# A change to a kernel

A Trainium2 kernel in raw Bass. Each change is traced through the code before it is run; then its result is given, and at the end why.

## The inputs

From the reference program:

~~~python
kernel_name = 'mk_gnn_preln_d2_gnn_r8_d3d61d'
~~~

The reference program's inputs, by name, type and shape:

~~~text
x: float32 [1250, 1024]
src: int32 [20000]
dst: int32 [20000]
edge_weight: float32 [20000]
L0_gnn_wenc: float32 [500, 1024]
L0_gnn_benc: float32 [500]
L0_gnn_wdec: float32 [1024, 500]
L0_gnn_bdec: float32 [1024]
L0_gnn_conv_weight: float32 [500, 500]
L0_gnn_lin_weight: float32 [500, 500]
L1_gnn_W: float32 [1024, 1024]
L1_gnn_b: float32 [1024]
~~~

## The kernel

This version passes the check below. Parts that the changes do not touch are left out, as marked.

~~~python
from contextlib import ExitStack
import concourse.bass as bass
from concourse import mybir
ALU = mybir.AluOpType
ACT = mybir.ActivationFunctionType
AX = mybir.AxisListType.X
F32 = mybir.dt.float32
F32R = mybir.dt.float32r
F16 = mybir.dt.float16
BF16 = mybir.dt.bfloat16
I32 = mybir.dt.int32
U32 = mybir.dt.uint32
NODES, D, F, EDGES = 1250, 1024, 500, 20000
P = 128
T = 10
KD = D // P
KF = 4
FP = KF * P
B = 2 * P
NB = 5
S = 500
NS = 3
W = 25
NW = NODES // W
WS = S // W
WC = W * T
SUB = 5
SD = W // SUB
KC = SD * T
ROWS = NODES // SD
EP = 125
RG = ROWS // EP
ALIGN = 16
ROW = 128
HC = EDGES // ALIGN // EP
CH = EDGES // EP
RING = 3
UNITS = 4
STG = 4
XBANKS = 6
LATE = 2
XRING = 6
WPARTS = 3
LAG = 3
SIGS = 4
FIRST = 6
ZRING = 9
AHEAD = 2
HSCALE = 1024.0
MAGIC = 12582912.0
EPS = 1e-5
KEY, SLO, W1, W2, W3 = range(5)
QS = ((0, 4), (4, 8), (8, 10))
W1_LOADS = 4
W1_CUTS = {(0, 0): (0, 1, 2, 3, 4), (0, 1): (5,), (0, 2): (6,), (0, 3): (7,)}
def tile_rows(t):
    return min(P, NODES - P * t)
def feat_rows(f):
    return min(P, F - P * f)
def block_cols(b):
    return min(B, NODES - B * b)
def agg_cols(n):
    return min(S, NODES - S * n)
def schedule():
    def turn(b):
        return [("t", b, q) for q in range(KD // 2)]
    def statistics(a, b):
        return [("stats", t) for t in range(a, b)] + [("scale", a, b)]
    def norms(b):
        return [("norm", 2 * b), ("norm", 2 * b + 1)]
    def encoder(b):
        return [("e", b, f) for f in range(KF)]
    def mix(*lists):
        return [s for _, _, s in sorted(((j + 0.5) / len(l), i, s) for i, l in enumerate(lists) for j, s in enumerate(l))]
    cut_we = [("cut", "we", k) for k in range(KD)]
    cut_wc = [("cut", "wc", k) for k in range(KF)]
    cut_wl = [("cut", "wl", k) for k in range(KF)]
    steps = [("stats", 0), ("starts",), ("stats", 1), ("scale", 0, 2)] + norms(0) + turn(0) + [("lo", *s) for s in turn(0)] + cut_we
    dense = encoder(0)[:2] + statistics(2, 4) + norms(1) + encoder(0)[2:] + turn(1) + [("edges",)]
    for b in range(1, NB - 1):
        dense += mix(statistics(2 * b + 2, 2 * b + 4) + norms(b + 1), encoder(b)[:2]) + turn(b + 1)
        if b == NB - 2:
            dense += [("load", "wc")]
        dense += encoder(b)[2:]
    dense += mix(encoder(NB - 1), cut_wc) + [("load", "wl")]
    dense += [("g", t) for t in range(5)] + mix(cut_wl, [("g", t) for t in range(5, T)]) + [("swl", 0, f) for f in range(KF)]
    cost = {"e": 1.1, "g": 2.0, "swl": 1.5}
    stream = [(0, ("hot", 0)), (0, ("hot", 1))]
    for w in range(NW):
        stream += [(w, ("win", w))]
        if w == WS + STG:
            stream += [(w, ("raw", 0))]
        if w + 2 < NW:
            stream += [(w, ("hot", w + 2))]
    begin = dense.index(("edges",)) + 1
    total, spent, late = sum(cost.get(s[0], 0.0) for s in dense[begin:]), 0.0, []
    for i, s in enumerate(dense + [("end",)]):
        while stream and i >= begin and (stream[0][0] * total <= spent * NW or s[0] == "end"):
            if stream[0][1] == ("hot", 0):
                steps += [("lo", *g) for g in late]
                late = []
            steps += [stream.pop(0)[1]]
            if len(late) > LAG:
                steps += [("lo", *late.pop(0))]
        if s[0] != "end":
            steps += [s]
            if i >= begin:
                spent += cost.get(s[0], 0.0)
        if s[0] in ("e", "g", "t", "edges"):
            late += [s]
        if len(late) > LAG:
            steps += [("lo", *late.pop(0))]
    steps += [("lo", *g) for g in late]
    turned = [("c", t, q) for t in range(T) for q in range(len(QS))]
    steps += [("general",)]
    for n in range(NS):
        if n:
            steps += [("swl", n, f) for f in range(KF)]
        units = [("unit", n, k) for k in range(T)]
        steps += units[:AHEAD]
        for k in range(T):
            steps += units[k + AHEAD:k + AHEAD + 1]
            if turned and (n == 0 and k > 1 or n == 1):
                steps += [turned.pop(0) for _ in range(2) if turned]
                if not turned:
                    steps += [("load", "wd")]
# ... lines 127 to 151 left out
def build(nc, x, edge_rows, heads_dst, nat_src, nat_dst, nat_w,
          wenc, benc, wdec, wconv, wlin, w1, b1, out):
    adj = nc.dram_tensor("adj_scratch", (P, NW, WC), F32).ap()
    rest = nc.dram_tensor("rest_scratch", (P, T, NODES), F16).ap()
    STEPS = schedule()
    banks_of, before_in_bank, accs, his, last, turns = {}, {}, {}, {}, {}, {}
    def bank_for(g, first, n):
        i = turns.get((first, n), 0)
        turns[first, n] = i + 1
        banks_of[g] = first + i % n
        before_in_bank[g] = last.get(banks_of[g])
        last[banks_of[g]] = g
    dense = (0, XBANKS)
# ... lines 165 to 171 left out
        elif s[0] in ("t", "e", "g", "z", "bias", "edges"):
            bank_for(s, *dense)
        elif s[0] in ("p", "o"):
# ... lines 175 to 183 left out
    with ExitStack() as ctx:
        base = (nc.sbuf_base + 31) // 32 * 32
        def at(name, shape, dt, off):
            n = 1
            for s in shape[1:]:
                n *= s
            assert base + off + n * (2 if dt in (F16, BF16) else 4) <= nc.sbuf_usable_end, name
            return nc.alloc_sbuf_tensor_at(name, shape, dt, offset=base + off)
        def sem(name):
            return ctx.enter_context(nc.semaphore(name))
        top = [0]
        def small(name, shape, dt):
            n = 1
            for s in shape[1:]:
                n *= s
            off = top[0]
            top[0] += (n * (2 if dt in (F16, BF16) else 4) + 31) // 32 * 32
            return at(name, shape, dt, off)
# ... lines 202 to 209 left out
        ident16 = small("ident16", [128, 128], F16)
        identb = small("identb", [128, 128], BF16)
        lane = small("lane", [128, 128], F32)
        pcol = small("pcol", [128, 1], F32)
# ... lines 214 to 216 left out
        stats = small("stats", [P, 2, 2, 6], F32)
        mv = small("mv", [P, T, 2], F32)
# ... lines 219 to 223 left out
        dis = small("dis", [P, T], F32)
# ... lines 225 to 227 left out
        csum = small("csum", [P, T], F32)
        cb = small("cb", [P, T], F32)
        minus_half = small("minus_half", [P, 2], F32)
        epsc = small("epsc", [P, 1], F32)
        wbase = small("wbase", [EP, RG], F32)
# ... lines 233 to 237 left out
        R_HT = (top[0] + 31) // 32 * 32
        R_C = R_HT + 40000
        R_H0T = R_HT + 65536 + 4 * B * ZRING
        R_STG = R_H0T + 32768
        R_RAW = R_STG + 4000 + SIGS * B * 4
        R_G = R_RAW + 20000
        R_OX = R_G + 40960
        R_X = R_OX + (RING * SUB * (256 + 8 * KC) + 31) // 32 * 32
        R_END = R_X + 4 * 4096
# ... lines 247 to 249 left out
        h0T = [[at(f"h0T{b}{i}", [P, KD, B], F32R, R_H0T + 16384 * b + 8192 * i) for i in range(2)] for b in range(2)]
# ... lines 251 to 254 left out
        we = [at(f"we{i}", [P, KD, F], F32R, R_G + 16000 * i) for i in range(2)]
        h0 = [at(f"h0_{i}", [P, D], F32, R_X + 4096 * i if i < 4 else R_G + 32768 + 4096 * (i - 4)) for i in range(XRING)]
        edges = at("edges", [EP, RG, 3, ROW], I32, R_RAW)
        er = [at(f"er{i}", [EP, RG, ROW], F32, R_RAW + 3072 + 1024 * i) for i in range(5)]
        fld = at("fld", [EP, 5, RG, ROW], BF16, R_RAW + 3072 + 1024 * 5)
# ... lines 260 to 262 left out
        before = at("before", [EP, HC, ROWS], F16, R_C)
        wc = [at(f"wc{i}", [P, KF, F], F32R, R_X + 8000 * i) for i in range(2)]
        g_ = [at(f"g{i}", [P, T, F], F32R, R_G + 20000 * i) for i in range(2)]
        wl = [at(f"wl{i}", [P, KF, F], F32R, R_H0T + 8000 * i) for i in range(2)]
        units = [at(f"unit{i}", [P, UNITS, S], F32R, R_H0T + 16384 + 8000 * i) for i in range(2)]
# ... lines 268 to 273 left out
        raw = at("raw", [P, WS, T, W], F32, R_RAW)
# ... lines 275 to 286 left out
        cut_of = {
            "we": (at("we_raw", [P, KD, F], F32, R_G + 16000), we),
            "wc": (at("wc_raw", [P, KF, F], F32, R_X + 8000), wc),
            "wl": (at("wl_raw", [P, KF, F], F32, R_H0T + 8000), wl),
            "wd": (at("wd_raw", [P, KF, D], F32, R_C), wd),
            "w1": (at("w1_raw", [P, KD, D], F32, R_HT + 32768), w1s),
        }
        bank = [ctx.enter_context(nc.psum_tensor(f"bank{i}", [128, 512], F32)) for i in range(8)]
# ... lines 295 to 297 left out
        rows_in = sem("rows_in")
# ... lines 299 to 302 left out
        we_in = [sem(f"we_in{i}") for i in range(2)]
# ... lines 304 to 309 left out
        iotas = sem("iotas")
        idents = sem("idents")
        vec = sem("vec")
# ... lines 313 to 326 left out
        acc_ready = sem("acc_ready")
# ... lines 328 to 330 left out
        cut_ready = {n: sem(f"{n}_ready") for n in ("we", "wc", "wl", "wd", "w1")}
        sig_ready = sem("sig_ready")
        mv_ready = sem("mv_ready")
        std_ready = sem("std_ready")
        var_ready = sem("var_ready")
        power_ready = sem("power_ready")
        deg_parts = sem("deg_parts")
        deg_sums = sem("deg_sums")
        dsq_ready = sem("dsq_ready")
        rstd_ready = sem("rstd_ready")
        relu_ready = sem("relu_ready")
        wl_used = sem("wl_used")
        unit_hi = sem("unit_hi")
# ... lines 344 to 361 left out
        def acc_done(eng, g):
            eng.wait_ge(acc_ready, accs[g] + 1)
        def hi_done(eng, g):
            eng.wait_ge(hi_ready, his[g] + 1)
        def read_done(eng, g):
            eng.wait_ge(bank_free, accs[g] + 1)
        def cut_done(eng, name, k):
            eng.wait_ge(cut_ready[name], k + 1)
        def cut_lo(eng, ops, s):
            raw_w, parts = cut_of[s[1]]
            eng.wait_ge(cut_hi, cuts[s] + 1)
            ops.tensor_tensor(parts[1][:, s[2], :], raw_w[:, s[2], :], parts[0][:, s[2], :].bitcast(F32),
                              ALU.subtract).then_inc(cut_ready[s[1]], 1)
        def loaded(eng, name, k):
            done = {"w1": w1_in[k * W1_LOADS // KD], "we": we_in[k * 2 // KD]}.get(name) or cut_in[name]
            eng.wait_ge(done, 16)
        def z_free(eng, b, k):
            i = b * KD + k - ZRING
            if i >= 0:
                acc_done(eng, ("o", 2 * (i // KD) + 1, 1))
        @block.sync
        def _(sp):
            def rows(a, t):
                return a[P * t:P * t + tile_rows(t), :]
            def load_raw(n, done):
                sp.dma_start(raw[:, 0:agg_cols(n) // W, :, :].rearrange("p w s d -> p w (s d)"),
                             adj[:, WS * n:WS * n + agg_cols(n) // W, :]).then_inc(done, 16)
            sp.dma_start(heads_i[:], heads_dst).then_inc(heads_in, 16)
            for t in range(XRING):
                sp.dma_start(h0[t][0:tile_rows(t), :], rows(x, t)).then_inc(x_in[t], 16)
                if t in (1, 3):
                    ks = slice(KD // 4 * (t - 1), KD // 4 * (t + 1))
                    sp.dma_start(cut_of["we"][0][:, ks, :], wenc.rearrange("(k p) f -> p k f", p=P)[:, ks, :]).then_inc(we_in[t // 2], 16)
            sp.dma_start(benc_c[:], benc).then_inc(benc_in, 16)
            for s in STEPS:
                if s[0] == "win":
                    w = s[1]
                    sp.wait_ge(stage_ready, w + 1)
                    sp.dma_start(adj[:, w, :], stage[:, w % STG, :]).then_inc(stage_out[w % STG], 16)
# ... lines 401 to 414 left out
                elif s[0] == "t" and s[2] == KD // 2 - 1:
                    acc_done(sp, s)
                    for t in range(2 * s[1] + XRING, min(2 * s[1] + XRING + 2, T)):
                        sp.dma_start(h0[t % XRING][0:tile_rows(t), :], rows(x, t)).then_inc(x_in[t], 16)
                elif s == ("load", "wc"):
                    acc_done(sp, ("t", NB - 1, KD // 2 - 1))
                    sp.dma_start(cut_of["wc"][0][:], wconv.rearrange("(k p) f -> p k f", p=P)).then_inc(cut_in["wc"], 16)
                elif s == ("load", "wl"):
                    acc_done(sp, ("e", NB - 1, KF - 1))
                    sp.dma_start(cut_of["wl"][0][:], wlin.rearrange("(k p) f -> p k f", p=P)).then_inc(cut_in["wl"], 16)
                elif s == ("load", "w1"):
                    acc_done(sp, ("p", T - 1, 1))
                    for i in range(W1_LOADS):
                        ks = slice(KD * i // W1_LOADS, KD * (i + 1) // W1_LOADS)
                        sp.dma_start(cut_of["w1"][0][:, ks, :],
                                     w1.rearrange("(k p) f -> p k f", p=P)[:, ks, :]).then_inc(w1_in[i], 16)
                elif s[0] == "raw":
                    n = s[1]
# ... lines 433 to 451 left out
                elif s[0] == "layer1":
                    read_done(sp, ("p", T - 1, 1))
                    m = sp.value_load(missed[0:1, 0:1], min_val=0, max_val=1)
                    with sp.If(m != 0):
                        for b in range(NB):
                            if b:
                                sp.wait_ge(rest_used, b)
                            sp.dma_start(a2_rest[:, :, 0:block_cols(b)], rest[:, :, B * b:B * b + block_cols(b)]).then_inc(rest_in, 16)
                            sp.wait_ge(rest_in, 16 * (b + 1))
                        acc_done(sp, ("bias",))
                        for b in range(NB):
                            if b:
                                acc_done(sp, ("z", b - 1, KD - 1))
                            sp.dma_start(a2_rest[:, :, 0:block_cols(b)], rest[:, :, B * b:B * b + block_cols(b)]).then_inc(rest_in, 16)
                            sp.wait_ge(rest_in, 16 * (NB + b + 1))
                    sp.wait_ge(stage_ready, NW)
                elif s[0] == "o":
# ... lines 469 to 479 left out
        def _(pool):
            def iota(o, pattern, first, step):
                nc.gpsimd.iota(o, pattern, base=first, channel_multiplier=step,
                               allow_small_or_imprecise_dtypes=True).then_inc(iotas, 1)
            iota(lane[:], [[1, 128]], 0, 0)
            iota(pcol[:], [[0, 1]], 0, 1)
            iota(firsts[:], [[SD, ROWS]], 0, 0)
            iota(wbase[:], [[-SD * EP, RG]], 0, -SD)
            iota(iota_s[:], [[1, 128]], 0, 0)
            iota(iota_k[:], [[1, WC]], 1, 0)
            nc.gpsimd.memset(epsc[:], EPS).then_inc(iotas, 1)
            nc.gpsimd.memset(ones[:], 1.0).then_inc(iotas, 1)
            nc.gpsimd.memset(ones16[:], 1.0).then_inc(iotas, 1)
            nc.gpsimd.memset(mv[:], 1.0).then_inc(iotas, 1)
            nc.gpsimd.memset(minus_half[:], -0.5).then_inc(iotas, 1)
            pool.wait_ge(iotas, 11)
            nc.gpsimd.memset(hT[0][96:128, KF - 1, :].bitcast(F32), 1.0).then_inc(bias_rows, 1)
            nc.gpsimd.memset(hT[1][96:128, KF - 1, :].bitcast(F32), 0.0).then_inc(bias_rows, 1)
            pool.wait_ge(bias_rows, 2)
            pool.wait_ge(starts_ready, 1)
            for j in range(RG):
                nc.gpsimd.indirect_dma_start(edges[:, j, :, :].rearrange("p f e -> p (f e)"), None, edge_rows,
                                             bass.IndirectOffsetOnAxis(ap=start[:, j:j + 1], axis=0)).then_inc(rows_in, 16)
            pool.wait_ge(iotas, 11)
            for s in STEPS:
                if s[0] == "scale":
                    t0, t1 = s[1:]
                    pool.wait_ge(var_ready, t0 // 2 + 1)
                    nc.gpsimd.tensor_tensor(std[:, t0:t1], dis[:, t0:t1], minus_half[:, 0:t1 - t0], ALU.pow).then_inc(power_ready, 1)
                elif s[0] == "general":
                    pool.wait_ge(missed_ready, 1)
                    m = pool.value_load(missed[0:1, 0:1], min_val=0, max_val=1)
                    with pool.If(m != 0):
                        pool.wait_ge(stage_ready, NW)
                        nc.gpsimd.memset(dacc[:], 0.0).then_inc(gen_deg, 1)
                        with pool.Fori(0, NW) as w:
                            pool.wait_ge(gen_deg, w + 1)
                            pool.wait_ge(gen_stage, 3 * w + 3)
                            nc.gpsimd.tensor_tensor(dacc[:], dacc[:], stage[:, 1, :], ALU.add).then_inc(gen_deg, 1)
                        pool.wait_ge(gen_deg, NW + 1)
                    pool.wait_ge(stage_ready, NW)
                elif s[0] == "o":
                    t = s[1]
                    n = tile_rows(t)
                    pool.wait_ge(bt_ready, t + 1)
                    pool.wait_ge(h1_ready, T)
                    nc.gpsimd.tensor_tensor(x1[t][0:n, :], x1[t][0:n, :], bt[0:n, :], ALU.add).then_inc(xo_ready, 1)
        @block.scalar
        def _(act):
            act.wait_ge(iotas, 11)
            for s in STEPS:
                if s[0] == "norm":
                    t = s[1]
                    n = tile_rows(t)
                    act.wait_ge(rstd_ready, t // 2 + 1)
                    nc.scalar.activation(h0[t % XRING][0:n, :], h0[t % XRING][0:n, :], ACT.Relu, bias=nbias[0:n, t:t + 1],
                                         scale=rstd[0:n, t:t + 1]).then_inc(relu_ready, 1)
                elif s[0] == "roots1":
                    t = s[1]
                    n = tile_rows(t)
                    act.wait_ge(mv_ready, T + t + 1)
                    nc.scalar.activation(std[0:n, t:t + 1], mv[0:n, t:t + 1, 1], ACT.Sqrt, bias=epsc[0:n, :]).then_inc(std_ready, 1)
                elif s[0] == "degrees":
                    act.wait_ge(deg_sums, 1)
                    nc.scalar.activation(dsq[:], deg[:], ACT.Sqrt).then_inc(dsq_ready, 1)
                elif s[0] == "cut":
                    raw_w, parts = cut_of[s[1]]
                    loaded(act, s[1], s[2])
                    if s[1:] == ("w1", 0):
                        act.wait_ge(h1_ready, T)
                    nc.scalar.copy(parts[0][:, s[2], :], raw_w[:, s[2], :]).then_inc(cut_hi, 1)
                elif s[0] == "t":
                    b, q = s[1:]
# ... lines 553 to 556 left out
                    nc.scalar.copy(h0T[b % 2][0][:, 2 * q:2 * q + 2, 0:n],
                                   bank[banks_of[s]][:, 0:2 * B].rearrange("p (k n) -> p k n", k=2)[:, :, 0:n]).then_inc(hi_ready, 1)
                elif s[0] == "e":
                    b, f = s[1:]
# ... lines 561 to 569 left out
                    nc.scalar.activation(sig[0:m, i, 0:n], bank[banks_of[s]][0:m, 0:n], ACT.Sigmoid,
                                         bias=benc_c[0:m, f:f + 1]).then_inc(sig_ready, 1)
                elif s[0] == "g":
                    t = s[1]
                    n = tile_rows(t)
                    acc_done(act, s)
                    nc.scalar.copy(g_[0][0:n, t, :], bank[banks_of[s]][0:n, 0:F]).then_inc(hi_ready, 1)
                elif s[0] == "edges":
                    act.wait_ge(cap_acc, 1)
                    for o, i, c in ((kkey[:], 0, 0), (skey[:], 0, ROWS), (wq[:, :, 0, :], 1, 0), (wq[:, :, 1, :], 1, ROWS)):
                        ins = nc.scalar.copy(o, wbank[i][:, c:c + ROWS].unsqueeze(2).broadcast_to([128, ROWS, 2]))
                    ins.then_inc(cols_ready, 1)
                elif s[0] == "win":
                    w = s[1]
                    act.wait_ge(pair_used, w + 1)
                    o = wbank[w % 2][:, 0:2 * WC].rearrange("p (i c s d) -> p c i s d", i=SUB, c=2, s=T)
                    nc.scalar.copy(cnt[:, :, W * w:W * w + W].rearrange("p s (i d) -> p i s d", i=SUB), o[:, 0]).then_inc(cnt_ready, 1)
                    if w >= STG:
                        act.wait_ge(stage_out[w % STG], 16 * (w // STG))
                    nc.scalar.copy(stage[:, w % STG, :].rearrange("p (s i d) -> p i s d", s=T, i=SUB), o[:, 1]).then_inc(stage_ready, 1)
                elif s[0] == "general":
                    act.wait_ge(missed_ready, 1)
                    m = act.value_load(missed[0:1, 0:1], min_val=0, max_val=1)
                    with act.If(m != 0):
# ... lines 594 to 596 left out
                        with act.Fori(0, NW) as w:
                            act.wait_ge(gen_used, CH * w + CH + 1)
                            act.wait_ge(gen_deg, w + 1)
                            nc.scalar.copy(stage[:, 0, :], wbank[0][:, WC:2 * WC]).then_inc(gen_stage, 1)
                            nc.scalar.copy(cnt[:, :, bass.ds(w * W, W)],
                                           wbank[0][:, 0:WC].rearrange("p (s d) -> p s d", d=W)).then_inc(gen_stage, 1)
                            nc.scalar.copy(stage[:, 1, :], wbank[0][:, 0:WC]).then_inc(gen_stage, 1)
                            act.wait_ge(gen_stage, 3 * w + 3)
                            act.dma_start(adj[:, bass.ds(w, 1), :], stage[:, 0:1, :]).then_inc(gen_out, 16)
                            act.wait_ge(gen_out, 16 * w + 16)
                        with act.Fori(0, NW) as w:
                            act.wait_ge(gen_rest, 2 * w + 2)
                            act.dma_start(rest[:, :, bass.ds(w * W, W)], rest16[1][:].rearrange("p (t d) -> p t d", d=W)).then_inc(gen_out, 16)
                            act.wait_ge(gen_out, 16 * NW + 16 * w + 16)
                        act.wait_ge(gen_rest, 2 * NW)
# ... lines 612 to 641 left out
                elif s[0] == "z":
                    b, k = s[1:]
                    acc_done(act, s)
                    z_free(act, b, k)
                    nc.scalar.copy(z[0][:, (b * KD + k) % ZRING, 0:block_cols(b)], bank[banks_of[s]][:, 0:block_cols(b)]).then_inc(hi_ready, 1)
                elif s[0] == "o":
                    t = s[1]
# ... lines 649 to 651 left out
                    if t >= 1:
                        act.wait_ge(xo_ready, t)
                    nc.scalar.activation(bt[0:n, :], b1_bc[0:n, :], ACT.Copy, scale=cb[0:n, t:t + 1]).then_inc(bt_ready, 1)
        @block.vector
        def _(dve):
            chain = [0]
            v = nc.vector
            def link(ins):
                chain[0] += 1
                ins.then_inc(vec, 1)
                dve.wait_ge(vec, chain[0])
            def divide(o, tmp, a, n):
                link(v.tensor_scalar(tmp, a, 1.0 / n, -(n - 1) / (2.0 * n), ALU.mult, ALU.add))
                link(v.tensor_scalar(o, tmp, MAGIC, MAGIC, ALU.add, ALU.subtract))
            def statistics(t, src, n, rows):
                for i in range(2):
                    if n > 1 and i == 0:
                        dve.wait_ge(mv_ready, n - 1)
                    ins = v.bn_stats(stats[0:rows, t % 2, i, :], src[:, 512 * i:512 * (i + 1)])
                link(ins)
                v.bn_aggr(mv[0:rows, t, :], stats[0:rows, t % 2, :, :].rearrange("p a b -> p (a b)")).then_inc(mv_ready, 1)
            def norm1(t):
                n = tile_rows(t)
                dve.wait_ge(mv_ready, T + t + 1)
                dve.wait_ge(std_ready, t + 1)
                r, m = rstd[0:n, t:t + 1], nbias[0:n, t:t + 1]
                link(v.reciprocal(r, std[0:n, t:t + 1]))
                link(v.tensor_tensor(r, r, dis_s[0:n, t:t + 1], ALU.mult))
                v.scalar_tensor_tensor(m, mv[0:n, t, 0:1], -1.0, r, ALU.mult, ALU.mult).then_inc(rstd_ready, 1)
            dve.wait_ge(iotas, 11)
            v.tensor_scalar(ident16[:], lane[:], pcol[:], None, ALU.is_equal)
            v.tensor_scalar(identb[:], lane[:], pcol[:], None, ALU.is_equal)
            v.tensor_scalar(ident[:], lane[:], pcol[:], None, ALU.is_equal).then_inc(idents, 1)
            dve.wait_ge(idents, 1)
            dve.wait_ge(heads_in, 16)
            link(v.tensor_copy(heads[:], heads_i[:]))
            for c in range(HC):
                ins = v.tensor_scalar(before[:, c, :], firsts[:], heads[:, c:c + 1], None, ALU.is_gt)
            ins.then_inc(before_ready, 1)
            for s in STEPS:
# ... lines 692 to 694 left out
                    dve.wait_ge(x_in[t], 16)
                    statistics(t, h0[t % XRING][0:n, :], t, n)
                elif s[0] == "starts":
                    dve.wait_ge(starts_acc, 1)
                    link(v.tensor_scalar(start_f[:], wbank[1][0:EP, 2 * ROWS + 2:2 * ROWS + 2 + RG], -1.0, 0.0, ALU.add, ALU.max))
                    v.tensor_copy(start[:], start_f[:]).then_inc(starts_ready, 1)
                elif s[0] == "scale":
                    t0, t1 = s[1:]
                    dve.wait_ge(mv_ready, t1)
                    y, q, var = std[:, t0:t1], dsq[:, t0:t1], dis[:, t0:t1]
                    v.tensor_scalar(var, mv[:, t0:t1, 1], EPS, None, ALU.add).then_inc(var_ready, 1)
                    dve.wait_ge(power_ready, t0 // 2 + 1)
                    link(v.scalar_tensor_tensor(q, y, -0.5, y, ALU.mult, ALU.mult))
                    link(v.tensor_tensor(q, q, var, ALU.mult))
                    link(v.scalar_tensor_tensor(rstd[:, t0:t1], q, 1.5, y, ALU.add, ALU.mult))
                    v.scalar_tensor_tensor(nbias[:, t0:t1], mv[:, t0:t1, 0], -1.0, rstd[:, t0:t1], ALU.mult, ALU.mult).then_inc(rstd_ready, 1)
                elif s[0] == "cut":
                    cut_lo(dve, v, s)
                elif s[0] == "edges":
                    dve.wait_ge(rows_in, 16 * RG)
                    wt = edges[:, :, 2, :].bitcast(F32)
                    sf, df, a, b, r = [e[:] for e in er]
                    f = [fld[:, i, :, :] for i in range(5)]
                    v.tensor_copy(sf, edges[:, :, 0, :])
                    link(v.tensor_copy(f[W1], wt))
                    v.tensor_copy(df, edges[:, :, 1, :])
                    link(v.tensor_tensor(r, wt, f[W1], ALU.subtract))
                    link(v.tensor_scalar(a, sf, 1.0 / P, -(P - 1) / (2.0 * P), ALU.mult, ALU.add))
                    v.tensor_copy(f[W2], r)
                    link(v.tensor_scalar(b, a, MAGIC, MAGIC, ALU.add, ALU.subtract))
                    v.tensor_tensor(f[W3], r, f[W2], ALU.subtract)
                    v.scalar_tensor_tensor(f[SLO], b, -float(P), sf, ALU.mult, ALU.add)
                    link(v.tensor_tensor(df, df, wbase[:].unsqueeze(2).broadcast_to([EP, RG, ROW]), ALU.add))
                    link(v.tensor_scalar(a, df, 0.0, None, ALU.is_ge))
                    link(v.scalar_tensor_tensor(sf, df, float(SD), a, ALU.is_lt, ALU.mult))
                    v.tensor_reduce(cap[:], sf.rearrange("p g e -> p (g e)"), AX, ALU.add)
                    link(v.scalar_tensor_tensor(a, b, float(SD), df, ALU.mult, ALU.add))
                    v.scalar_tensor_tensor(f[KEY], a, 1.0, sf, ALU.add, ALU.mult).then_inc(fields_ready, 1)
                elif s == ("lo", "edges"):
                    s = s[1:]
                    acc_done(dve, s)
                    v.tensor_copy(wq[:, :, 2, :], bank[banks_of[s]][:, 0:ROWS].unsqueeze(2).broadcast_to([128, ROWS, 2])).then_inc(bank_free, 1)
                    dve.wait_ge(cols_ready, 1)
                    v.tensor_scalar(missed[:], wbank[0][0:1, 2 * ROWS:2 * ROWS + 1], float(EDGES), None, ALU.is_lt).then_inc(missed_ready, 1)
                elif s[0] == "hot":
                    w = s[1]
# ... lines 741 to 747 left out
                    v.tensor_tensor(key, places, kkey[:, ws, :].unsqueeze(2).broadcast_to([128, SUB, KC // 2, 2]),
                                    ALU.is_equal).then_inc(key_ready, 1)
                    v.tensor_tensor(o_src[:, r, :, :].rearrange("p w (c i) -> p w c i", i=2), lanes,
                                    skey[:, ws, :].unsqueeze(2).broadcast_to([128, SUB, 64, 2]), ALU.is_equal)
                    dve.wait_ge(key_ready, w + 1)
                    shape = [128, SUB, WPARTS, KC // 2, 2]
                    v.tensor_tensor(o_key[:, r, :, 1:, :].rearrange("p w n (c i) -> p w n c i", i=2), key.unsqueeze(2).broadcast_to(shape),
                                    wq[:, ws, :, :].unsqueeze(3).broadcast_to(shape), ALU.mult).then_inc(pair_ready, 1)
                elif s[:2] == ("lo", "t"):
                    s = s[1:]
# ... lines 758 to 783 left out
                        def glink(ins):
                            n[0] += 1
                            ins.then_inc(gen_fields, 1)
                            dve.wait_ge(gen_fields, n[0])
# ... lines 788 to 801 left out
                        def keyed(m_, rel, hi_, width):
                            v.tensor_scalar(a, rel, 0.0, None, ALU.is_ge).then_inc(gen_fields, 1)
                            dve.wait_ge(gen_fields, m_ + 1)
                            v.scalar_tensor_tensor(a, rel, float(width), a, ALU.is_lt, ALU.mult).then_inc(gen_fields, 1)
                            dve.wait_ge(gen_fields, m_ + 2)
                            v.scalar_tensor_tensor(d_, hi_, float(width), rel, ALU.mult, ALU.add).then_inc(gen_fields, 1)
                            dve.wait_ge(gen_fields, m_ + 3)
                            v.scalar_tensor_tensor(key, d_, 1.0, a, ALU.add, ALU.mult).then_inc(gen_fields, 1)
# ... lines 810 to 938 left out
        def _(pe):
            def take(g):
                if before_in_bank[g] is not None:
                    read_done(pe, before_in_bank[g])
                elif banks_of[g] >= XBANKS:
                    pe.wait_ge(stage_ready, NW)
                return bank[banks_of[g]]
            def product(o, lhs, rhs, first, last):
                pe.matmul(o, lhs[0], rhs[0], start=first, stop=False, skip_group_check=True)
                pe.matmul(o, lhs[0], rhs[1], start=False, stop=False, skip_group_check=True)
                return pe.matmul(o, lhs[1], rhs[0], start=False, stop=last, skip_group_check=True)
# ... lines 950 to 965 left out
            def layer1(parts):
                for s in STEPS[STEPS.index(("layer1",)) + 1:]:
                    if s[0] == "bias":
# ... lines 969 to 976 left out
                        if len(parts) > 1:
                            for b in range(NB):
# ... lines 979 to 985 left out
                                if b < NB - 1:
                                    ins.then_inc(rest_used, 1)
                        ins.then_inc(acc_ready, 1)
                    elif s[0] == "z":
                        b, f = s[1:]
# ... lines 991 to 998 left out
                        else:
                            ins = layer1_z(take(s)[:, 0:c], b, f, range(T), parts)
                        ins.then_inc(acc_ready, 1)
                    elif s[0] == "o":
                        t = s[1]
# ... lines 1004 to 1007 left out
                        for i, k in [(i, k) for k in range(KD) for i in range(2)] if t == 0 else [(i, k) for i in range(2) for k in range(KD)]:
                            cut_done(pe, "w1", k)
                            slot = (t // 2 * KD + k) % ZRING
                            ins = product(os[i], [z[j][:, slot, c:c + n] for j in range(2)],
                                          [w1s[j][:, k, 512 * i:512 * (i + 1)] for j in range(2)], k == 0, k == KD - 1)
                            if k == KD - 1:
                                ins.then_inc(acc_ready, 1)
            pe.wait_ge(before_ready, 1)
            for j in range(RG):
                for c in range(HC):
                    ins = pe.matmul(wbank[1][0:EP, 2 * ROWS + 2 + j:2 * ROWS + 3 + j], before[:, c, EP * j:EP * (j + 1)], ones16[0:EP, :],
                                    start=(j == 0 and c == 0), stop=(c == HC - 1), skip_group_check=True)
            ins.then_inc(starts_acc, 1)
            for s in STEPS:
                if s[0] == "edges":
                    pe.wait_ge(fields_ready, 1)
                    for i, (o, c) in enumerate(((wbank[0], 0), (wbank[0], ROWS), (wbank[1], 0), (wbank[1], ROWS), (take(s), 0))):
# ... lines 1025 to 1027 left out
                        if i == 3:
                            ins.then_inc(fields_turned, 1)
                    ins.then_inc(acc_ready, 1)
                    pe.matmul(wbank[0][0:1, 2 * ROWS:2 * ROWS + 1], cap[:], ones[0:EP, 0:1], start=False, stop=True,
                              skip_group_check=True).then_inc(cap_acc, 1)
# ... lines 1033 to 1043 left out
                        ins = pe.matmul(o[:, KC:2 * KC], o_src[:, r, i, :], o_key[:, r, i, 3, :], start=False, stop=(i == SUB - 1),
                                        skip_group_check=True)
                    ins.then_inc(pair_used, 1)
                elif s[0] == "t":
                    b, q = s[1:]
                    o = take(s)
                    pe.wait_ge(relu_ready, 2 * b + 2)
                    for i in range(2):
                        for j in range(2):
                            k, t = 2 * q + i, 2 * b + j
                            n = tile_rows(t)
                            ins = pe.transpose(o[:, B * i + P * j:B * i + P * j + n], h0[t % XRING][0:n, 128 * k:128 * (k + 1)],
                                               ident[0:n, 0:n])
                    ins.then_inc(acc_ready, 1)
                elif s[0] == "e":
                    b, f = s[1:]
                    m, c = feat_rows(f), block_cols(b)
                    o = take(s)[0:m, 0:c]
                    read_done(pe, ("t", b, KD // 2 - 1))
                    for k in range(KD):
                        cut_done(pe, "we", k)
                        ins = product(o, [we[i][:, k, P * f:P * f + m] for i in range(2)],
                                      [h0T[b % 2][i][:, k, 0:c] for i in range(2)], k == 0, k == KD - 1)
                    ins.then_inc(acc_ready, 1)
                elif s[0] == "g":
                    t = s[1]
                    n = tile_rows(t)
                    o = take(s)[0:n, 0:F]
                    read_done(pe, ("e", t // 2, KF - 1))
                    for k in range(KF):
                        cut_done(pe, "wc", k)
                        r = feat_rows(k)
                        ins = product(o, [hT[i][0:r, k, P * t:P * t + n] for i in range(2)],
                                      [wc[i][0:r, k, :] for i in range(2)], k == 0, k == KF - 1)
                    ins.then_inc(acc_ready, 1)
                elif s[0] == "general":
                    pe.wait_ge(missed_ready, 1)
                    m = pe.value_load(missed[0:1, 0:1], min_val=0, max_val=1)
                    with pe.If(m != 0):
                        def pair(k, first):
                            pe.wait_ge(gen_pair, k + 1)
                            key, o = gen_key[:], wbank[0]
                            pe.matmul(o[:, 0:WC], gen_src[0][:], key, start=first, stop=False, skip_group_check=True)
                            for part in gen_src[1:]:
                                ins = pe.matmul(o[:, WC:2 * WC], part[:], key, start=False, stop=False, skip_group_check=True)
                            ins.then_inc(gen_used, 1)
                        def counted(k, first):
                            pe.wait_ge(gen_pair, k + NW * CH + 1)
                            pe.matmul(wbank[0][:, 0:WC], gen_src[0][:], gen_key[:], start=first, stop=False,
                                      skip_group_check=True).then_inc(gen_used, 1)
# ... lines 1094 to 1164 left out
def kernel(**inputs):
# ... lines 1166 to 1169 left out
    def rows(v, pad):
        v = np.concatenate([v, np.full(ROW + ALIGN, pad, v.dtype)]).view(np.int32)
        return np.lib.stride_tricks.sliding_window_view(v, ROW)[0:EDGES + ALIGN:ALIGN]
    def natural(v):
        return np.ascontiguousarray(v.reshape(EP, CH))
    def padded(v):
        return np.ascontiguousarray(np.concatenate([v, np.zeros((FP - len(v), *v.shape[1:]), v.dtype)]))
# ... lines 1177 to 1188 left out
    args = [nc.dram_tensor(n, v.shape, mybir.dt.from_np(v.dtype), kind="ExternalInput").ap() for n, v in arrays.items()]
    out = nc.dram_tensor("out", (NODES, D), F32, kind="ExternalOutput").ap()
# ... lines 1191 to 1194 left out
~~~

## The check

Each version is built for the chip and then run in the instruction-level simulator with its race detector on. The run must end, and the outputs must be finite and agree with the reference within bounds. A version can fail by a data race, a semaphore race, a deadlock, NaN or inf, wrong values, a read of memory that it has not written, or a refusal by the build. The simulator fills memory that was never written with NaN and refuses most reads of bytes that still belong to an earlier tile.

## Change 1, to the kernel above

~~~diff
--- before.py
+++ after.py
@@ -41,11 +41,13 @@
 LATE = 2
 XRING = 6
 WPARTS = 3
-LAG = 3
+LAG = 2
 SIGS = 4
 FIRST = 6
 ZRING = 9
 AHEAD = 2
+OPEN = 4.0
+PAIR = 2
 HSCALE = 1024.0
 MAGIC = 12582912.0
 EPS = 1e-5
@@ -64,8 +66,8 @@
 def schedule():
     def turn(b):
         return [("t", b, q) for q in range(KD // 2)]
-    def statistics(a, b):
-        return [("stats", t) for t in range(a, b)] + [("scale", a, b)]
+    def statistics(b):
+        return [("stats", 2 * b), ("stats", 2 * b + 1), ("var", 2 * b, 2 * b + 2), ("scale", 2 * b, 2 * b + 2)]
     def norms(b):
         return [("norm", 2 * b), ("norm", 2 * b + 1)]
     def encoder(b):
@@ -75,25 +77,36 @@
     cut_we = [("cut", "we", k) for k in range(KD)]
     cut_wc = [("cut", "wc", k) for k in range(KF)]
     cut_wl = [("cut", "wl", k) for k in range(KF)]
-    steps = [("stats", 0), ("starts",), ("stats", 1), ("scale", 0, 2)] + norms(0) + turn(0) + [("lo", *s) for s in turn(0)] + cut_we
-    dense = encoder(0)[:2] + statistics(2, 4) + norms(1) + encoder(0)[2:] + turn(1) + [("edges",)]
-    for b in range(1, NB - 1):
-        dense += mix(statistics(2 * b + 2, 2 * b + 4) + norms(b + 1), encoder(b)[:2]) + turn(b + 1)
+    opening = [("swl", 0, f) for f in range(KF)]
+    t0 = turn(0)
+    lo = [("lo", *s) for s in t0]
+    steps = statistics(0)[:3] + [("starts",), ("idents",)] + statistics(0)[3:] + norms(0) + statistics(1)[:3] + cut_we[:1]
+    steps += t0[:1] + statistics(1)[3:] + cut_we[1:2] + t0[1:2] + lo[:2] + cut_we[2:3] + t0[2:] + cut_we[3:4] + lo[2:]
+    steps += cut_we[4:6] + norms(1)[:1] + cut_we[6:] + norms(1)[1:] + [("parts",)]
+    dense = encoder(0)[:PAIR] + [("fields",)] + turn(1) + statistics(2) + norms(2) + encoder(0)[PAIR:] + [("edges",)]
+    for b in range(1, NB):
+        e = encoder(b)
+        dense += e[:1] + (turn(b + 1) if b + 1 < NB else [])
         if b == NB - 2:
             dense += [("load", "wc")]
-        dense += encoder(b)[2:]
-    dense += mix(encoder(NB - 1), cut_wc) + [("load", "wl")]
-    dense += [("g", t) for t in range(5)] + mix(cut_wl, [("g", t) for t in range(5, T)]) + [("swl", 0, f) for f in range(KF)]
-    cost = {"e": 1.1, "g": 2.0, "swl": 1.5}
+        if b + 2 < NB:
+            dense += mix(e[1:], statistics(b + 2) + norms(b + 2))
+        elif b + 1 < NB:
+            dense += e[1:]
+        else:
+            dense += e[1:2] + mix(e[2:], cut_wc)
+    dense += [("load", "wl")] + [("g", t) for t in range(4)] + mix(cut_wl, [("g", t) for t in range(4, T)]) + opening[:2]
+    def due(w):
+        return w + OPEN * (NW - w) / NW
     stream = [(0, ("hot", 0)), (0, ("hot", 1))]
     for w in range(NW):
-        stream += [(w, ("win", w))]
+        stream += [(due(w), ("win", w))]
         if w == WS + STG:
-            stream += [(w, ("raw", 0))]
+            stream += [(due(w), ("raw", 0))]
         if w + 2 < NW:
-            stream += [(w, ("hot", w + 2))]
+            stream += [(due(w), ("hot", w + 2))]
     begin = dense.index(("edges",)) + 1
-    total, spent, late = sum(cost.get(s[0], 0.0) for s in dense[begin:]), 0.0, []
+    total, spent, late = sum(s[0] in ("e", "g", "swl") for s in dense[begin:]), 0, []
     for i, s in enumerate(dense + [("end",)]):
         while stream and i >= begin and (stream[0][0] * total <= spent * NW or s[0] == "end"):
             if stream[0][1] == ("hot", 0):
@@ -105,7 +118,7 @@
         if s[0] != "end":
             steps += [s]
             if i >= begin:
-                spent += cost.get(s[0], 0.0)
+                spent += s[0] in ("e", "g", "swl")
         if s[0] in ("e", "g", "t", "edges"):
             late += [s]
         if len(late) > LAG:
@@ -117,7 +130,7 @@
         if n:
             steps += [("swl", n, f) for f in range(KF)]
         units = [("unit", n, k) for k in range(T)]
-        steps += units[:AHEAD]
+        steps += units[:AHEAD] + (opening[2:] if n == 0 else [])
         for k in range(T):
             steps += units[k + AHEAD:k + AHEAD + 1]
             if turned and (n == 0 and k > 1 or n == 1):
@@ -334,6 +347,7 @@
         std_ready = sem("std_ready")
         var_ready = sem("var_ready")
         power_ready = sem("power_ready")
+        parts_ready = sem("parts_ready")
         deg_parts = sem("deg_parts")
         deg_sums = sem("deg_sums")
         dsq_ready = sem("dsq_ready")
@@ -389,9 +403,10 @@
             sp.dma_start(heads_i[:], heads_dst).then_inc(heads_in, 16)
             for t in range(XRING):
                 sp.dma_start(h0[t][0:tile_rows(t), :], rows(x, t)).then_inc(x_in[t], 16)
-                if t in (1, 3):
-                    ks = slice(KD // 4 * (t - 1), KD // 4 * (t + 1))
-                    sp.dma_start(cut_of["we"][0][:, ks, :], wenc.rearrange("(k p) f -> p k f", p=P)[:, ks, :]).then_inc(we_in[t // 2], 16)
+                if t == 3:
+                    for i in range(2):
+                        ks = slice(KD // 2 * i, KD // 2 * (i + 1))
+                        sp.dma_start(cut_of["we"][0][:, ks, :], wenc.rearrange("(k p) f -> p k f", p=P)[:, ks, :]).then_inc(we_in[i], 16)
             sp.dma_start(benc_c[:], benc).then_inc(benc_in, 16)
             for s in STEPS:
                 if s[0] == "win":
@@ -496,13 +511,13 @@
             nc.gpsimd.memset(hT[0][96:128, KF - 1, :].bitcast(F32), 1.0).then_inc(bias_rows, 1)
             nc.gpsimd.memset(hT[1][96:128, KF - 1, :].bitcast(F32), 0.0).then_inc(bias_rows, 1)
             pool.wait_ge(bias_rows, 2)
-            pool.wait_ge(starts_ready, 1)
-            for j in range(RG):
-                nc.gpsimd.indirect_dma_start(edges[:, j, :, :].rearrange("p f e -> p (f e)"), None, edge_rows,
-                                             bass.IndirectOffsetOnAxis(ap=start[:, j:j + 1], axis=0)).then_inc(rows_in, 16)
-            pool.wait_ge(iotas, 11)
             for s in STEPS:
-                if s[0] == "scale":
+                if s[0] == "starts":
+                    pool.wait_ge(starts_ready, 1)
+                    for j in range(RG):
+                        nc.gpsimd.indirect_dma_start(edges[:, j, :, :].rearrange("p f e -> p (f e)"), None, edge_rows,
+                                                     bass.IndirectOffsetOnAxis(ap=start[:, j:j + 1], axis=0)).then_inc(rows_in, 16)
+                elif s[0] == "var":
                     t0, t1 = s[1:]
                     pool.wait_ge(var_ready, t0 // 2 + 1)
                     nc.gpsimd.tensor_tensor(std[:, t0:t1], dis[:, t0:t1], minus_half[:, 0:t1 - t0], ALU.pow).then_inc(power_ready, 1)
@@ -527,6 +542,7 @@
         @block.scalar
         def _(act):
             act.wait_ge(iotas, 11)
+            nc.scalar.activation(csum[:, 0:1], epsc[:], ACT.Sigmoid)
             for s in STEPS:
                 if s[0] == "norm":
                     t = s[1]
@@ -574,6 +590,13 @@
                     n = tile_rows(t)
                     acc_done(act, s)
                     nc.scalar.copy(g_[0][0:n, t, :], bank[banks_of[s]][0:n, 0:F]).then_inc(hi_ready, 1)
+                elif s[0] == "parts":
+                    act.wait_ge(rows_in, 16 * RG)
+                    sf, df, a = [e[:] for e in er[0:3]]
+                    nc.scalar.copy(fld[:, W1, :, :], edges[:, :, 2, :].bitcast(F32))
+                    nc.scalar.activation(a, edges[:, :, 0, :], ACT.Copy, bias=-(P - 1) / (2.0 * P), scale=1.0 / P)
+                    nc.scalar.copy(df, edges[:, :, 1, :])
+                    nc.scalar.copy(sf, edges[:, :, 0, :]).then_inc(parts_ready, 1)
                 elif s[0] == "edges":
                     act.wait_ge(cap_acc, 1)
                     for o, i, c in ((kkey[:], 0, 0), (skey[:], 0, ROWS), (wq[:, :, 0, :], 1, 0), (wq[:, :, 1, :], 1, ROWS)):
@@ -678,11 +701,9 @@
                 link(v.reciprocal(r, std[0:n, t:t + 1]))
                 link(v.tensor_tensor(r, r, dis_s[0:n, t:t + 1], ALU.mult))
                 v.scalar_tensor_tensor(m, mv[0:n, t, 0:1], -1.0, r, ALU.mult, ALU.mult).then_inc(rstd_ready, 1)
-            dve.wait_ge(iotas, 11)
-            v.tensor_scalar(ident16[:], lane[:], pcol[:], None, ALU.is_equal)
-            v.tensor_scalar(identb[:], lane[:], pcol[:], None, ALU.is_equal)
+            dve.wait_ge(iotas, 2)
             v.tensor_scalar(ident[:], lane[:], pcol[:], None, ALU.is_equal).then_inc(idents, 1)
-            dve.wait_ge(idents, 1)
+            dve.wait_ge(iotas, 3)
             dve.wait_ge(heads_in, 16)
             link(v.tensor_copy(heads[:], heads_i[:]))
             for c in range(HC):
@@ -698,11 +719,18 @@
                     dve.wait_ge(starts_acc, 1)
                     link(v.tensor_scalar(start_f[:], wbank[1][0:EP, 2 * ROWS + 2:2 * ROWS + 2 + RG], -1.0, 0.0, ALU.add, ALU.max))
                     v.tensor_copy(start[:], start_f[:]).then_inc(starts_ready, 1)
+                elif s[0] == "idents":
+                    dve.wait_ge(iotas, 11)
+                    v.tensor_scalar(ident16[:], lane[:], pcol[:], None, ALU.is_equal)
+                    v.tensor_scalar(identb[:], lane[:], pcol[:], None, ALU.is_equal).then_inc(idents, 1)
+                elif s[0] == "var":
+                    t0, t1 = s[1:]
+                    dve.wait_ge(iotas, 11)
+                    dve.wait_ge(mv_ready, t1)
+                    v.tensor_scalar(dis[:, t0:t1], mv[:, t0:t1, 1], EPS, None, ALU.add).then_inc(var_ready, 1)
                 elif s[0] == "scale":
                     t0, t1 = s[1:]
-                    dve.wait_ge(mv_ready, t1)
                     y, q, var = std[:, t0:t1], dsq[:, t0:t1], dis[:, t0:t1]
-                    v.tensor_scalar(var, mv[:, t0:t1, 1], EPS, None, ALU.add).then_inc(var_ready, 1)
                     dve.wait_ge(power_ready, t0 // 2 + 1)
                     link(v.scalar_tensor_tensor(q, y, -0.5, y, ALU.mult, ALU.mult))
                     link(v.tensor_tensor(q, q, var, ALU.mult))
@@ -710,21 +738,17 @@
                     v.scalar_tensor_tensor(nbias[:, t0:t1], mv[:, t0:t1, 0], -1.0, rstd[:, t0:t1], ALU.mult, ALU.mult).then_inc(rstd_ready, 1)
                 elif s[0] == "cut":
                     cut_lo(dve, v, s)
-                elif s[0] == "edges":
-                    dve.wait_ge(rows_in, 16 * RG)
+                elif s[0] == "fields":
+                    dve.wait_ge(parts_ready, 1)
                     wt = edges[:, :, 2, :].bitcast(F32)
                     sf, df, a, b, r = [e[:] for e in er]
                     f = [fld[:, i, :, :] for i in range(5)]
-                    v.tensor_copy(sf, edges[:, :, 0, :])
-                    link(v.tensor_copy(f[W1], wt))
-                    v.tensor_copy(df, edges[:, :, 1, :])
-                    link(v.tensor_tensor(r, wt, f[W1], ALU.subtract))
-                    link(v.tensor_scalar(a, sf, 1.0 / P, -(P - 1) / (2.0 * P), ALU.mult, ALU.add))
+                    v.tensor_tensor(r, wt, f[W1], ALU.subtract)
+                    link(v.tensor_scalar(b, a, MAGIC, MAGIC, ALU.add, ALU.subtract))
                     v.tensor_copy(f[W2], r)
-                    link(v.tensor_scalar(b, a, MAGIC, MAGIC, ALU.add, ALU.subtract))
+                    link(v.tensor_tensor(df, df, wbase[:].unsqueeze(2).broadcast_to([EP, RG, ROW]), ALU.add))
                     v.tensor_tensor(f[W3], r, f[W2], ALU.subtract)
                     v.scalar_tensor_tensor(f[SLO], b, -float(P), sf, ALU.mult, ALU.add)
-                    link(v.tensor_tensor(df, df, wbase[:].unsqueeze(2).broadcast_to([EP, RG, ROW]), ALU.add))
                     link(v.tensor_scalar(a, df, 0.0, None, ALU.is_ge))
                     link(v.scalar_tensor_tensor(sf, df, float(SD), a, ALU.is_lt, ALU.mult))
                     v.tensor_reduce(cap[:], sf.rearrange("p g e -> p (g e)"), AX, ALU.add)
@@ -1012,6 +1036,7 @@
                                           [w1s[j][:, k, 512 * i:512 * (i + 1)] for j in range(2)], k == 0, k == KD - 1)
                             if k == KD - 1:
                                 ins.then_inc(acc_ready, 1)
+            pe.wait_ge(iotas, 11)
             pe.wait_ge(before_ready, 1)
             for j in range(RG):
                 for c in range(HC):
@@ -1047,24 +1072,33 @@
                 elif s[0] == "t":
                     b, q = s[1:]
                     o = take(s)
-                    pe.wait_ge(relu_ready, 2 * b + 2)
-                    for i in range(2):
-                        for j in range(2):
-                            k, t = 2 * q + i, 2 * b + j
-                            n = tile_rows(t)
-                            ins = pe.transpose(o[:, B * i + P * j:B * i + P * j + n], h0[t % XRING][0:n, 128 * k:128 * (k + 1)],
+                    ahead = [(g, 0) for g in range(KD // 2)] if s == ("t", 0, 0) else []
+                    rest_of = [(q, 1)] if b == 0 else [(q, 0), (q, 1)]
+                    for g, j in ahead + rest_of:
+                        t = 2 * b + j
+                        n = tile_rows(t)
+                        pe.wait_ge(relu_ready, t + 1)
+                        into = bank[banks_of["t", b, g]]
+                        for i in range(2):
+                            k = 2 * g + i
+                            ins = pe.transpose(into[:, B * i + P * j:B * i + P * j + n], h0[t % XRING][0:n, 128 * k:128 * (k + 1)],
                                                ident[0:n, 0:n])
                     ins.then_inc(acc_ready, 1)
                 elif s[0] == "e":
                     b, f = s[1:]
-                    m, c = feat_rows(f), block_cols(b)
-                    o = take(s)[0:m, 0:c]
-                    read_done(pe, ("t", b, KD // 2 - 1))
-                    for k in range(KD):
+                    if b == 0 and f < PAIR:
+                        group = range(PAIR) if f == 0 else ()
+                    else:
+                        group = (f,)
+                    os = [take(("e", b, g))[0:feat_rows(g), 0:block_cols(b)] for g in group]
+                    for k in range(KD if group else 0):
+                        read_done(pe, ("t", b, k // 2))
                         cut_done(pe, "we", k)
-                        ins = product(o, [we[i][:, k, P * f:P * f + m] for i in range(2)],
-                                      [h0T[b % 2][i][:, k, 0:c] for i in range(2)], k == 0, k == KD - 1)
-                    ins.then_inc(acc_ready, 1)
+                        for o, g in zip(os, group):
+                            ins = product(o, [we[i][:, k, P * g:P * g + feat_rows(g)] for i in range(2)],
+                                          [h0T[b % 2][i][:, k, 0:block_cols(b)] for i in range(2)], k == 0, k == KD - 1)
+                            if k == KD - 1:
+                                ins.then_inc(acc_ready, 1)
                 elif s[0] == "g":
                     t = s[1]
                     n = tile_rows(t)
~~~

### Trace

1. Hunks in diff order.
 - Constants: LAG 3 to 2; OPEN and PAIR added.
 - `schedule`: new steps "var", "idents", "parts", "fields"; opening, encoder and stream order rewritten; two of the opening "swl" steps move behind the first units.
 - New semaphore `parts_ready`.
 - SP: both `we` loads now follow the load of `h0[3]`.
 - Pool: gathers into `edges` move under "starts"; the `pow` moves from "scale" to "var"; a second `wait_ge(iotas, 11)` goes.
 - ACT: a dummy Sigmoid into `csum[:, 0:1]`; "parts" writes `fld[W1]` and `er[0..2]`.
 - DVE: the opening `wait_ge(iotas, 11)` becomes 2, then 3; `ident16` and `identb` move to "idents"; `dis` is written in "var"; "fields" replaces "edges".
 - PE: `wait_ge(iotas, 11)` added; "t" transposes tile 0 ahead for block 0; "e" pairs f=0 and f=1 for block 0.

2. Schedule, first trips: stats 0, stats 1, var(0,2), starts, idents, scale(0,2), norm 0, norm 1, stats 2, stats 3, var(2,4), cut we 0, t(0,0), scale(2,4), and so on. Each "scale" follows its "var". Pool at var(0,2) waits for `var_ready` 1, which DVE raises before its own "starts". Pool then reaches "starts" and waits for `starts_ready` 1. DVE raises that after `starts_acc`, which PE raises ahead of its step loop. No cycle appears in this opening.

3. `we` loads: SP issues them without any wait and `loaded` takes `we_in[k * 2 // KD]`, giving index 0 for k=0..3 and 1 for k=4..7. The slices are 0:4 and 4:8, each with its own semaphore reaching 16. Matched.

4. ACT dummy: `epsc` is the seventh increment of `iotas`, and ACT has waited for 11, so the operand is written. The bias is an immediate and the output is one fp32 column, which ScalarE may write. Later users of `csum` are in left-out lines; nothing is claimed of them.

5. "parts": could ACT read `edges` early? `act.wait_ge(rows_in, 16 * RG)` needs every gather in full, 16 each. The four writes end in one `parts_ready` increment, the same one-increment-at-the-end form as `cols_ready`. ScalarE is a strict FIFO by the Trainium skill's tensor-engine page. DVE waits for `parts_ready` 1 before it reads W1, sf, df and a. In "fields", r precedes a linked b, so the vec wait covers r before the W2 copy and W3. The df add is linked before `is_ge`, and SLO reads the old sf before the linked rewrite of sf. Sound.

6. PE "t", block 0: at ("t",0,0) `ahead` writes tile 0 into the banks of t(0,0) to t(0,3). These are the first entries of the dense rotation, so banks 0 to 3 with no earlier holder, and `relu_ready` 1 is awaited. Each later step adds (q,1) with `relu_ready` 2 and then one `acc_ready` increment. The count stays one per step, in order. `ident` carries `idents` 1; PE's path to it is DVE's in-order completion, then later `rstd_ready`, then ACT's `relu_ready`. Ordered.

7. PE "e", block 0: e(0,0) issues both groups into banks 4 and 5 and increments `acc_ready` for f=0 and then f=1 at k=7. e(0,1) has an empty group and adds nothing, so the counts agree. For k=0..7 it waits for `read_done` of t(0,0..3) and `cut_done`; all those "lo" and cut steps stand earlier in STEPS. Closed.

8. DVE opening. Pool's increments in order: lane 1, pcol 2, firsts 3, wbase 4, iota_s 5, iota_k 6, epsc 7, ones 8, ones16 9, `memset(mv[:], 1.0)` 10, minus_half 11. `ident` needs lane and pcol: value 2 suffices. `before` needs firsts: value 3 suffices. wbase is read in "fields", after "var" has waited for 11.

9. What else did the removed wait at 11 cover? Question: does DVE touch `mv` before 11? stats 0 ends in `v.bn_aggr(mv[0:rows, t, :], ...)`, which writes mv[0:128, 0, :], and stats 1 writes mv[0:128, 1, :]. The `dve.wait_ge(iotas, 11)` of "var" comes third in STEPS, after both writes.

10. Could another wait order them? Before the first bn_aggr DVE waits for `iotas` 2 and 3, `heads_in` 16 (SP's DMA), `vec` (its own), and `x_in[0]` 16 (SP's unconditional DMA). For t=0 the `mv_ready` wait is skipped, since n > 1 fails. None of these follows Pool's tenth instruction. In the other direction, Pool's memset waits for nothing. The three left-out lines ahead of the `x_in` wait belong to the unchanged head of the "stats" branch; the printed lines show no `iotas` wait there. At value 3, seven Pool instructions may still be outstanding, so the memset of all of `mv` and bn_aggr's write of columns 0 and 1 overlap with no order. The engines run independently by the Trainium skill's architecture page; only semaphores order them. The later wait at 11 comes too late to order the two writes.

11. Remaining: `stats` and `h0` have no Pool writer in the preamble. `idents` now reaches 2 from one engine in order. Parts of `kernel`, `layer1`, `layer1_z` and `schedule` are left out and are not used here.

12. Ranking: the one fault found is the unordered pair of writes to `mv`, Pool's memset against DVE's bn_aggr for tiles 0 and 1. It is met at the very start and does not depend on data. In simulated time the memset probably finishes before x arrives, so values would likely be right, but a detector that goes by ordering should report it. The forecast is a data race.

Verdict before the run: it fails with a data race (chance of passing: 14 in 100).

### Result

The version failed with a data race.

~~~text
RaceCondition: Single-core race (core 0)
WRITE(mv_64) without proper synchronization with prior op WRITE(mv_64) which is Pool instruction #15, but this WRITE is only synchronized with Pool instructions through #8.
Prior Instruction I-434 :  PL Memset out=[dt.float32@mv_64_set:[[20, 128], [1, 20]]] mode=Const constant=1065353216  update:S[iotas]++1
Current Instruction I-1406 : DVE BNStatsAggregate wait:S[vec]>=2 out=[dt.float32@mv_64_set:[[20, 128], [1, 2]]] in=[dt.float32@stats_63_set:[[24, 128], [1, 12]]]  update:S[mv_ready]++1
~~~

## Trying a fix

Steps 9 and 10 found this: the message's Pool #15 is the tenth `iotas` increment, `memset(mv[:], 1.0)`; #8 is `firsts`, the third, which DVE's last wait covers before I-1406, the `bn_aggr`. The wait at 11 must precede "stats".

~~~diff
--- before.py
+++ after.py
@@ -710,4 +710,5 @@
                 ins = v.tensor_scalar(before[:, c, :], firsts[:], heads[:, c:c + 1], None, ALU.is_gt)
             ins.then_inc(before_ready, 1)
+            dve.wait_ge(iotas, 11)
             for s in STEPS:
                 if s[0] == "stats":
~~~

Every `bn_aggr` now follows Pool's memset of `mv`, while `ident` and `before` keep their early start. The wait cannot deadlock, since Pool raises all eleven counts without waiting for DVE. No count or space changes. The remaining risk is a second fault hidden behind this early stop, in the rewritten order of the encoder, the stream or the late "swl" steps, whose bodies are partly left out. Chance of passing: 80 in 100.

The patched version passed the check.

The pass confirms the missing wait: the patch cures the fault, though it was not run on a chip. "The wait at 11 must precede "stats"" asks too much: a wait for 10 there already covers the memset. The patch gives up the overlap of Pool's increments 4 to 11 with DVE's first statistics, and makes the waits for 11 in "idents" and "var" redundant. "DVE's last wait" is loose: the wait that covers #8 is `dve.wait_ge(iotas, 3)`, the last on `iotas` before I-1406, while waits on `heads_in`, `x_in[0]` and `vec` follow it.

## Why change 1 failed

Two engines' writes to the same bytes need a wait that orders them; the rule stands in the message and in the Trainium skill's architecture page. Before the change, DVE's opening `dve.wait_ge(iotas, 11)` placed Pool's memset ahead of every DVE write of `mv`. On a chip nothing orders the two engines in the failing version either, so a late memset would put 1.0 over the mean and variance; whether the timing ever gives that was not run.

The trace in hindsight. The trace's forecast was right, and steps 9 and 10 decided it by asking what else the removed wait covered.

One count in step 10 is false: "At value 3, seven Pool instructions may still be outstanding". Increments 4 to 11 remain, which is eight; seven is the count up to and including the memset of `mv`. The finding does not depend on it.

Step 10 noted three left-out lines ahead of the `x_in` wait; the message settles that no wait there helps. Step 12's guess that the memset finishes first in simulated time is neither confirmed nor refuted by the message, which gives no times. The trace named no second fault, and the patched version's pass shows none.

To carry over. When a wait on a counting semaphore is lowered to start an engine earlier, number every increment in the producer's order and check each buffer the engine now touches before the later full wait, including buffers it only writes over an initialising memset.
